# A change to a kernel

A Trainium2 kernel in raw Bass. Each change is traced through the code before it is run; then its result is given, and at the end why.

## The inputs

From the reference program:

~~~python
kernel_name = 'mk_conv_attn_hybrid_d2_conv_nchw128_12ba79'
~~~

The reference program's inputs, by name, type and shape:

~~~text
x: float32 [4, 128, 64, 64]
L0_conv_norm_w: float32 [128]
L0_conv_norm_b: float32 [128]
L0_conv_Wq: float32 [128, 128]
L0_conv_bq: float32 [128]
L0_conv_Wk: float32 [128, 128]
L0_conv_bk: float32 [128]
L0_conv_Wv: float32 [128, 128]
L0_conv_bv: float32 [128]
L0_conv_Wo: float32 [128, 128]
L0_conv_bo: float32 [128]
L1_attn_Wq: float32 [128, 128]
L1_attn_bq: float32 [128]
L1_attn_Wk: float32 [128, 128]
L1_attn_bk: float32 [128]
L1_attn_Wv: float32 [128, 128]
L1_attn_bv: float32 [128]
L1_ffn_router_w: float32 [128, 8]
L1_ffn_router_b: float32 [8]
L1_ffn_expert_w: float32 [8, 128, 128]
L1_ffn_expert_b: float32 [8, 128]
~~~

## The kernel

This version passes the check below. Parts that the changes do not touch are left out, as marked.

~~~python
import concourse.bass as bass
from concourse import mybir
from contextlib import ExitStack
def conv_attn_hybrid_kernel(nc, x, norm_w, norm_b, wq, bq, wk, bk, wv, bv_rows, wo, bo,
                            l1_wqT, l1_bq, l1_wkvT, l1_bkv_rows, router_w, router_b_rows,
                            expert_w, expert_b9, c_ident, c_center, c_mean, c_group, c_sel, c_lower,
                            c_edges, out):
    fp32, bf16, fp16, i32 = mybir.dt.float32, mybir.dt.bfloat16, mybir.dt.float16, mybir.dt.int32
    ALU = mybir.AluOpType
    ACT = mybir.ActivationFunctionType
    AX = mybir.AxisListType
    B, C, N = x.shape
    P = 128
    T = 512
    NCH = N // T
    NALL = B * NCH
    KT = N // P
    KG = 1024
    NG = N // KG
    SLOTS = (T // P) * NG
    HQ = 256
    UNIT = 8
    DELAY = 4
    PV_START = 11
    SIDE_START = 27
    IMG = NCH * SLOTS
    LEAD = 3
    RP, RH = 5, 3
    E = router_w.shape[1]
    GPARTS = 3
    GROW = 32
    GROWS = GPARTS * GROW
    NB = N // 256
    GN_EPS = LN_EPS = 1e-5
    XHAT_MAX = float(4 * N) ** 0.5
    TOP = 32768.0
    PTOP = 16384.0
    RSQRT_SEED = float(0x5F3759DF)
    RSQRT_STEPS = 16
    SETUP_STEPS = 26
    PREP_STEPS = NCH + 23
    GATE_STEPS = 15
    LAG = 4
    GATE_STEP = 8
    KEY_LEAD, QUERY_LEAD = 2, 3
    VALUE_SLOT, STAT_SLOT, GROUP_SLOT, NORM_SLOT = 5, 3, 5, 7
    ctx = ExitStack()
    with ctx:
        def sb(name, shape, dt=fp32):
            return ctx.enter_context(nc.sbuf_tensor(name, shape, dt))
        def pb(name, shape):
            return ctx.enter_context(nc.psum_tensor(name, shape, fp32))
        def sem(name):
            return ctx.enter_context(nc.semaphore(name))
# ... lines 55 to 58 left out
        lower = sb("lower", [P, E * E])
# ... lines 60 to 99 left out
        xt = [sb(f"xt{k}", [P, T]) for k in range(2)]
        y = sb("y", [P, T])
        tsum, nmean, tsq, noff = ([sb(f"{n}{k}", [P, 4]) for k in range(2)] for n in ("tsum", "nmean", "tsq", "noff"))
# ... lines 103 to 109 left out
        t1 = sb("t1", [P, 2, T])
        lg, ex, em, gt, gr = (sb(n, [P, 4, E]) for n in ("lg", "ex", "em", "gt", "gr"))
        lm, es, er = (sb(n, [P, 4]) for n in ("lm", "es", "er"))
        rank = sb("rank", [P, 4, E])
        gparts = sb("gparts", [P, 4, P], bf16)
        gT = sb("gT", [P, T], bf16)
        zg = sb("zg", [P, 2, T])
        osb = zg[:, 0, :]
        ob = sb("ob", [P, T])
        above, equal = (ob[:, i * 4 * E * E:(i + 1) * 4 * E * E].rearrange("p (a n) -> p a n", a=4) for i in range(2))
        psS = pb("psS", [P, 2, KG])
        psO = pb("psO", [P, T])
        ps0 = pb("ps0", [P, T])
        ps1 = pb("ps1", [P, T])
        ps2 = pb("ps2", [P, T])
# ... lines 125 to 132 left out
        q_made, q_high, q_low = sem("q_made"), sem("q_high"), sem("q_low")
# ... lines 134 to 139 left out
        pv_done, heads_copied, layer0_out = (sem(n) for n in ("pv_done", "heads_copied", "layer0_out"))
        tokens_turned, summed, mean_made, squared, rsqrt_step, offset_made, scaled, norm_turned, normed = (
            [sem(f"{n}{k}") for k in range(2)] for n in
            ("tokens_turned", "summed", "mean_made", "squared", "rsqrt_step", "offset_made", "scaled", "norm_turned",
             "normed"))
        l1_q_made, l1_q_stored, l1_kv_made, l1_kv_stored, edges_masked, block_summed, window_added, window_cleared = (
            sem(n) for n in ("l1_q_made", "l1_q_stored", "l1_kv_made", "l1_kv_stored", "edges_masked",
                             "block_summed", "window_added", "window_cleared"))
        window_scaled, attended, t1_ready, logits_made, gate_step, exps_made = (
            sem(n) for n in ("window_scaled", "attended", "t1_ready", "logits_made", "gate_step", "exps_made"))
        gates_turned, gates_stored, gate_spread, gated, expert_done, result_ready, stored = (
            sem(n) for n in ("gates_turned", "gates_stored", "gate_spread", "gated", "expert_done",
                             "result_ready", "stored"))
        block = ctx.enter_context(nc.Block())
# ... lines 154 to 161 left out
        CONSTS = 16 * (len(early) + len(late))
        def first_slot(n):
            return LEAD + SLOTS * n
        def side_slot(n):
            return first_slot(n) + SIDE_START - SLOTS
        SCORE_AT = {first_slot(n) + i: (n, i) for n in range(NALL) for i in range(SLOTS)}
        KEY_AT = {first_slot(NCH * b) - KEY_LEAD + g: (b, g) for b in range(B) for g in range(NG)}
        QUERY_AT = {first_slot(n) - QUERY_LEAD: n for n in range(NALL)}
        VALUE_AT = {first_slot(NCH * b) + VALUE_SLOT + 2 * g: (b, g) for b in range(B) for g in range(NG)}
        PV_AT = {first_slot(n) + PV_START + UNIT * u + s: (n, u, s)
                 for n in range(NALL) for u in range(2) for s in range(UNIT)}
        SIDE_AT = {side_slot(n) + j: (n, j) for n in range(1, NALL + 4) for j in range(SLOTS)}
        RESIDUAL_AT = {first_slot(n) + SIDE_START - 2: n for n in range(NALL)}
        END = side_slot(NALL + 3) + 2
        LOAD_AT = {first_slot(NCH * (b - 1) + t) + (-1 if t else 8): (b, t) for b in range(1, B) for t in range(NCH)}
        STAT_AT = {first_slot(NCH * (b - 1) + t) + (STAT_SLOT if t else 12): (b, t) for b in range(1, B) for t in range(NCH)}
        GROUP_AT = {first_slot(NCH * b - 1) + GROUP_SLOT: b for b in range(1, B)}
        NORM_AT = {first_slot(NCH * b - 1) + NORM_SLOT + t: (b, t) for b in range(1, B) for t in range(NCH)}
        RING = [("group", 0)]
# ... lines 181 to 189 left out
        TURN = {job: r for r, job in enumerate(RING)}
        def bank(kind, i):
            return psS[:, TURN[kind, i] % 2, :]
        def has(n, lag):
            return lag <= n < NALL + lag
        def attend_step(n):
            return 1 if n == NALL + 1 else 13
        def ln1(n, j, after):
            if has(n, 2) and j == attend_step(n) + after:
                return n - 2
            if has(n, 3) and j + SLOTS == attend_step(n - 1) + after:
                return n - 3
            return None
        @block.sync
        def _(sp):
            def load_x(b, t):
                if b:
                    sp.wait_ge(q_made, NCH * (b - 1) + t + 1)
                    sp.wait_ge(v_made, NG * (b - 1) + t // 2 + 1)
                tile = slice(t * T, (t + 1) * T)
                sp.dma_start(h[:, tile], x[bass.ds(b, 1), :, tile].rearrange("a c n -> (a c) n")).then_inc(x_loaded[t], 16)
            def load_residual(n):
                if n >= 2:
                    sp.wait_ge(t1_ready, n - 1)
                c = n % NCH
                sp.dma_start(tt[:, n % 2, :], x[bass.ds(n // NCH, 1), :, c * T:(c + 1) * T].rearrange("a c n -> (a c) n")
                             ).then_inc(residual_loaded, 16)
            def store(m):
                sp.wait_ge(result_ready, m + 1)
                c = m % NCH
                sp.dma_start(out[bass.ds(m // NCH, 1), :, c * T:(c + 1) * T].rearrange("a c n -> (a c) n"),
                             ob[:, :]).then_inc(stored, 16)
            def turn(n, i):
                u, g = i // UNIT, i % NG
                k = SLOTS * n + i
                if i % UNIT == 0 and n:
                    sp.wait_ge(pv_done, UNIT * (2 * (n - 1) + u + 1))
                sp.wait_ge(low_split, k + 1)
                at = (i // NG) % 2 * P
                sp.dma_start_transpose(turned_p[:, u, g, :, at:at + P],
                                       split[:, k % RH, :, :].rearrange("p a n -> p (a n)")).then_inc(turned[k % RH], 16)
            for t in range(NCH):
                load_x(0, t)
            for dst, src in early:
                sp.dma_start(dst, src).then_inc(consts_loaded, 16)
            sp.wait_ge(setup_step, SETUP_STEPS)
            for slot in range(END):
                if slot - DELAY in SCORE_AT:
                    turn(*SCORE_AT[slot - DELAY])
                if slot in LOAD_AT:
                    load_x(*LOAD_AT[slot])
                if slot in SIDE_AT:
                    n, j = SIDE_AT[slot]
                    if j == 1 and has(n, 4):
                        store(n - 4)
                if slot in RESIDUAL_AT:
                    load_residual(RESIDUAL_AT[slot])
            sp.wait_ge(stored, 16 * NALL)
        def rsqrt_seed(eng, s, step, base, k):
            eng.tensor_scalar(s[1].bitcast(i32), s[0].bitcast(i32), 1, None, ALU.logical_shift_right).then_inc(step, 1)
            eng.wait_ge(step, base + k + 1)
            eng.tensor_scalar(s[3].bitcast(i32), s[1].bitcast(i32), -1.0, RSQRT_SEED, ALU.mult, ALU.add).then_inc(step, 1)
            eng.tensor_scalar(s[0], s[0], -0.5, None, ALU.mult).then_inc(step, 1)
            return k + 3
        def rsqrt_newton(eng, s, step, base, k, halves):
            for _ in range(3):
# ... lines 256 to 259 left out
                eng.wait_ge(step, base + k + 2)
                eng.tensor_tensor(s[1], s[2], halves, ALU.add).then_inc(step, 1)
                eng.wait_ge(step, base + k + 3)
                eng.tensor_tensor(s[3], s[3], s[1], ALU.mult).then_inc(step, 1)
# ... lines 264 to 266 left out
        def _(pool):
            nc.gpsimd.memset(ones, 1.0).then_inc(consts_made, 1)
            nc.gpsimd.memset(halves[:, :], 1.5).then_inc(consts_made, 1)
            nc.gpsimd.memset(sel[:, :, :], 0.0).then_inc(consts_made, 1)
            nc.gpsimd.memset(eb_s[:, :], 0.0).then_inc(consts_made, 1)
            def ln_mean(k, m):
                pool.wait_ge(summed[k], m + 1)
                nc.gpsimd.tensor_scalar(nmean[k][:, :], tsum[k][:, :], -1.0 / C, None, ALU.mult).then_inc(mean_made[k], 1)
            def ln_rsqrt(k, m):
                s = [rsm[k][:, i, :] for i in range(4)]
                assert rsqrt_newton(nc.gpsimd, s, rsqrt_step[k], RSQRT_STEPS * m, 4, halves[:, :]) == RSQRT_STEPS
                pool.wait_ge(rsqrt_step[k], RSQRT_STEPS * m + RSQRT_STEPS)
                nc.gpsimd.tensor_tensor(noff[k][:, :], nmean[k][:, :], s[3], ALU.mult).then_inc(offset_made[k], 1)
            def mask_edges(m):
                pool.wait_ge(l1_kv_stored, 2 * m + 2)
                for s in (0, 1):
                    last = nc.gpsimd.tensor_tensor(v3[:, :, 2 * s, :], v3[:, :, 1, :],
                                                   edges[:, s, :].unsqueeze(2).to_broadcast([P, 4, P]), ALU.mult)
                last.then_inc(edges_masked, 1)
            def side(n, j):
                if ln1(n, j, 1) is not None:
                    ln_mean(1, ln1(n, j, 1))
                if ln1(n, j, 3) is not None:
                    ln_rsqrt(1, ln1(n, j, 3))
                if has(n, 1):
                    if j == 1:
                        ln_mean(0, n - 1)
                    if j == 3:
                        ln_rsqrt(0, n - 1)
                    if j == 9:
                        mask_edges(n - 1)
            pool.wait_ge(consts_loaded, CONSTS)
            pool.wait_ge(consts_made, 6)
            for slot in range(END):
                if slot in SIDE_AT:
                    side(*SIDE_AT[slot])
        @block.scalar
        def _(act):
            for dst, src in late:
                act.dma_start(dst, src).then_inc(consts_loaded, 16)
            act.wait_ge(consts_loaded, CONSTS)
            act.wait_ge(consts_made, 4)
            nc.scalar.activation(sel[0:E * GPARTS, :, :].rearrange("p a n -> p (a n)"), self32, ACT.Copy).then_inc(consts_made, 1)
            nc.scalar.activation(identb[:, :], ident[:, :], ACT.Copy).then_inc(consts_made, 1)
            nc.scalar.activation(cabs, cols[:, 0:4], ACT.Abs).then_inc(abs_made, 1)
            for i, src in enumerate((wq_s, wk_s)):
                nc.scalar.activation(wabs[:, i, :], src[:, :], ACT.Abs).then_inc(abs_made, 1)
            act.wait_ge(setup_step, 3)
            nc.scalar.activation(wabs[:, 2, :], wvo_s[:, :], ACT.Abs).then_inc(abs_made, 1)
            act.wait_ge(setup_step, SETUP_STEPS)
            def normalise(b, t):
                if t == 0:
                    act.wait_ge(prep_step, PREP_STEPS * b + PREP_STEPS)
                tile = h[:, t * T:(t + 1) * T]
                nc.scalar.activation(tile, tile, ACT.Identity, bias=gsm[:, 6:7], scale=gsm[:, 5:6]).then_inc(h_ready, 1)
            def key_high(b, g):
                i = NG * b + g
                act.wait_ge(k_made, i + 1)
                nc.scalar.activation(kh[:, g * KG:(g + 1) * KG], bank("keys", i), ACT.Identity, bias=bk_c).then_inc(k_high, 1)
            def query_high(n):
                act.wait_ge(q_made, n + 1)
                nc.scalar.activation(qh[:, n % 2, :], ps1[:, :], ACT.Identity, bias=bq_c).then_inc(q_high, 1)
            def value_high(b, g):
                i = NG * b + g
                act.wait_ge(v_made, i + 1)
                nc.scalar.activation(vh[:, 8 * g:8 * g + 8, :], bank("values", i).rearrange("p (a n) -> p a n", a=8),
                                     ACT.Copy).then_inc(v_high, 1)
            def part_scales(n, i):
                t = (SLOTS * n + i) // NG
                act.wait_ge(max_joined, t + 1)
                nc.scalar.activation(rescale[:, t % 2, :], nb[:, t % 2, :], ACT.Exp, scale=-1.0,
                                     bias=nbm[:, t % 2:t % 2 + 1]).then_inc(parts_scaled, 1)
            def exponentiate(n, i):
                k = SLOTS * n + i
                t, g = k // NG, k % NG
                act.wait_ge(max_taken, k + 1)
                if k >= RP:
                    act.wait_ge(low_split, k - RP + 1)
                nc.scalar.activation(probs[:, k % RP, :], bank("scores", k), ACT.Exp, scale=sc[:, :],
                                     bias=nb[:, t % 2, g:g + 1],
                                     accum_out=rowsum[:, t % 2, g:g + 1]).then_inc(probs_made, 1)
            def split_high(n, i):
                k = SLOTS * n + i
                t, g = k // NG, k % NG
                if g == 0:
                    act.wait_ge(weights_made, t + 1)
                if k >= RH:
                    act.wait_ge(turned[k % RH], 16 * (k // RH))
                nc.scalar.activation(split[:, k % RH, 0, :], probs[:, k % RP, :], ACT.Copy,
                                     scale=weight[:, t % 2, g:g + 1]).then_inc(high_split, 1)
            def copy_heads(n):
                act.wait_ge(pv_done, 2 * UNIT * (n + 1))
                if n >= 3:
                    act.wait_ge(expert_done, E * (n - 3) + E - 1)
                nc.scalar.activation(osb, psO[:, :], ACT.Identity, scale=vsc[:, :], bias=bo_c).then_inc(heads_copied, 1)
            def ln_sums(k, m):
                act.wait_ge(tokens_turned[k], m + 1)
                if m:
                    act.wait_ge(scaled[k], m)
                for u in range(4):
                    part = slice(u * P, (u + 1) * P)
                    last = nc.scalar.activation(xt[k][:, part], ps0[:, part], ACT.Copy, accum_out=tsum[k][:, u:u + 1])
                last.then_inc(summed[k], 1)
            def ln_squares(k, m):
                act.wait_ge(mean_made[k], m + 1)
                for u in range(4):
                    part = slice(u * P, (u + 1) * P)
                    last = nc.scalar.activation(y[:, part], xt[k][:, part], ACT.Square, bias=nmean[k][:, u:u + 1],
                                                accum_out=tsq[k][:, u:u + 1])
                last.then_inc(squared[k], 1)
            def ln_scale(k, m, dst):
                act.wait_ge(offset_made[k], m + 1)
                if k == 1 and m:
                    act.wait_ge(gated, E * m)
                for u in range(4):
                    part = slice(u * P, (u + 1) * P)
                    last = nc.scalar.activation(dst[:, part], xt[k][:, part], ACT.Identity, scale=rsm[k][:, 3, u:u + 1],
                                                bias=noff[k][:, u:u + 1])
                last.then_inc(scaled[k], 1)
            def ln_store(k, m, dst, src):
                act.wait_ge(norm_turned[k], m + 1)
                nc.scalar.activation(dst[:, :], src[:, :], ACT.Copy).then_inc(normed[k], 1)
            def l1_query(m):
                act.wait_ge(l1_q_made, m + 1)
                nc.scalar.activation(q1[:, m % 2, :], ps0[:, :], ACT.Identity, bias=bq1_c).then_inc(l1_q_stored, 1)
            def scale_window(m, tiles_added):
                act.wait_ge(window_added, 4 * tiles_added)
                at = (2 * (m % NCH) + 1) * P
                nc.scalar.activation(mcur[:, :, :].rearrange("p a n -> p (a n)"), mst[:, at:at + 2 * P], ACT.Copy,
                                     scale=float(C) ** -0.5).then_inc(window_scaled, 1)
            def exp_logits(m):
                act.wait_ge(gate_step, GATE_STEPS * m + 3)
                nc.scalar.activation(ex[:, :, :], em[:, :, :], ACT.Exp).then_inc(exps_made, 1)
            def store_gates(m):
                act.wait_ge(gates_turned, m + 1)
                nc.scalar.activation(gT[:, :], ps2[:, 0:T // 2].bitcast(bf16), ACT.Copy).then_inc(gates_stored, 1)
            def side(n, j):
                if has(n, 3):
                    if j == 2:
                        ln_scale(1, n - 3, z)
                    if j == 3:
                        ln_store(1, n - 3, z, ps2)
                    if j == 4:
                        exp_logits(n - 3)
                    if j == GATE_STEP - 1:
                        store_gates(n - 3)
                if has(n, 1):
                    if j == 1:
                        ln_sums(0, n - 1)
                    if j == 2:
                        ln_squares(0, n - 1)
                    if j == 5:
                        ln_scale(0, n - 1, y)
                    if j == 6:
                        ln_store(0, n - 1, y, ps0)
                    if j == 9:
                        l1_query(n - 1)
                if has(n, 2) and j == attend_step(n) - 1:
                    scale_window(n - 2, min(n, NALL))
                if ln1(n, j, 1) is not None:
                    ln_sums(1, ln1(n, j, 1))
                if ln1(n, j, 2) is not None:
                    ln_squares(1, ln1(n, j, 2))
            for t in range(NCH):
                normalise(0, t)
            for slot in range(END):
# ... lines 433 to 452 left out
        def _(dve):
# ... lines 454 to 456 left out
                def link(ins):
                    nonlocal k
                    ins.then_inc(setup_step, 1)
                    k += 1
                    dve.wait_ge(setup_step, k)
# ... lines 462 to 496 left out
            def clear_window(b):
                v.memset(mst[:, 0:2 * P], 0.0).then_inc(window_cleared, 1)
            def prep_chain(b, k0):
                def link(ins):
                    ins.then_inc(prep_step, 1)
                    link.k += 1
                    dve.wait_ge(prep_step, PREP_STEPS * b + link.k)
                link.k = k0
                return link
            def tile_statistics(b, t):
                dve.wait_ge(x_loaded[t], 16 * (b + 1))
                v.bn_stats(bstats[:, t, :], h[:, t * T:(t + 1) * T]).then_inc(prep_step, 1)
# ... lines 509 to 575 left out
            def residual(m):
                dve.wait_ge(heads_copied, m + 1)
                dve.wait_ge(residual_loaded, 16 * (m + 1))
                v.tensor_tensor(tt[:, m % 2, :], osb, tt[:, m % 2, :], ALU.add).then_inc(layer0_out, 1)
            def ln_seed(k, m):
                dve.wait_ge(squared[k], m + 1)
                s = [rsm[k][:, i, :] for i in range(4)]
                v.tensor_scalar(s[0], tsq[k][:, :], 1.0 / C, LN_EPS, ALU.mult, ALU.add).then_inc(rsqrt_step[k], 1)
                dve.wait_ge(rsqrt_step[k], RSQRT_STEPS * m + 1)
                rsqrt_seed(v, s, rsqrt_step[k], RSQRT_STEPS * m, 1)
# ... lines 586 to 592 left out
            def add_windows(m, i):
                dve.wait_ge(block_summed, 2 * m + i + 1)
                if i:
                    dve.wait_ge(window_added, 4 * m + 2)
                elif m % NCH == 0:
                    dve.wait_ge(window_cleared, m // NCH + 1)
                slot = (2 * (m % NCH) + i) * P
                have = mst[:, slot:slot + 2 * P]
                v.tensor_tensor(have, ps0[:, 0:2 * P], have, ALU.add).then_inc(window_added, 1)
                v.tensor_copy(mst[:, slot + 2 * P:slot + 3 * P], ps0[:, 2 * P:3 * P]).then_inc(window_added, 1)
            def l1_residual(m):
                dve.wait_ge(attended, m + 1)
                v.tensor_tensor(t1[:, m % 2, :], ps0[:, :], tt[:, m % 2, :], ALU.add).then_inc(t1_ready, 1)
            def gate_chain(m, k0):
                def link(ins):
                    ins.then_inc(gate_step, 1)
                    link.k += 1
                    dve.wait_ge(gate_step, GATE_STEPS * m + link.k)
                link.k = k0
                return link
            def gate_logits(m):
                dve.wait_ge(logits_made, m + 1)
                link = gate_chain(m, 0)
                link(v.tensor_tensor(lg[:, :, :], ps2[:, 0:4 * E].rearrange("p (a n) -> p a n", a=4),
                                     rb_s[:, :].unsqueeze(1).to_broadcast([P, 4, E]), ALU.add))
                link(v.tensor_reduce(lm[:, :].unsqueeze(2), lg[:, :, :], AX.X, ALU.max))
                v.tensor_tensor(em[:, :, :], lg[:, :, :], lm[:, :].unsqueeze(2).to_broadcast([P, 4, E]),
                                ALU.subtract).then_inc(gate_step, 1)
            def gate_ranks(m):
                if m:
                    dve.wait_ge(stored, 16 * m)
                link = gate_chain(m, 3)
                grid = [P, 4, E, E]
                other, own = lg[:, :, :].unsqueeze(2).to_broadcast(grid), lg[:, :, :].unsqueeze(3).to_broadcast(grid)
                v.tensor_tensor(above[:, :, :].rearrange("p a (e n) -> p a e n", e=E), other, own, ALU.is_gt)
                link(v.tensor_tensor(equal[:, :, :].rearrange("p a (e n) -> p a e n", e=E), other, own, ALU.is_equal))
                link(v.tensor_tensor(equal[:, :, :], equal[:, :, :],
                                     lower[:, :].unsqueeze(1).to_broadcast([P, 4, E * E]), ALU.mult))
                link(v.tensor_tensor(above[:, :, :], above[:, :, :], equal[:, :, :], ALU.add))
                v.tensor_reduce(rank[:, :, :].rearrange("p a n -> p (a n)").unsqueeze(2),
                                above[:, :, :].rearrange("p a (e n) -> p (a e) n", e=E), AX.X,
                                ALU.add).then_inc(gate_step, 1)
            def gate_weights(m):
                dve.wait_ge(exps_made, m + 1)
                dve.wait_ge(gate_step, GATE_STEPS * m + 7)
                link = gate_chain(m, 7)
                link(v.scalar_tensor_tensor(gt[:, :, :], rank[:, :, :], 1.5, ex[:, :, :], ALU.is_lt, ALU.mult))
                link(v.tensor_reduce(es[:, :].unsqueeze(2), gt[:, :, :], AX.X, ALU.add))
                link(v.reciprocal(er[:, :], es[:, :]))
                link(v.tensor_tensor(gt[:, :, :], gt[:, :, :], er[:, :].unsqueeze(2).to_broadcast([P, 4, E]), ALU.mult))
                part = [gparts[:, :, 0:GROWS].rearrange("p a (r n) -> p a r n", n=GROW)[:, :, :, q * E:(q + 1) * E]
                        for q in range(GPARTS)]
                thrice = [P, 4, GPARTS, E]
                link(v.tensor_copy(part[0], gt[:, :, :].unsqueeze(2).to_broadcast(thrice)))
                link(v.tensor_tensor(gr[:, :, :], gt[:, :, :], gparts[:, :, 0:E], ALU.subtract))
                link(v.tensor_copy(part[1], gr[:, :, :].unsqueeze(2).to_broadcast(thrice)))
                v.tensor_tensor(part[2], gr[:, :, :].unsqueeze(2).to_broadcast(thrice),
                                gparts[:, :, E:2 * E].unsqueeze(2).to_broadcast(thrice), ALU.subtract).then_inc(gate_step, 1)
                assert link.k + 1 == GATE_STEPS, link.k
            def gate_input(m, e):
                dve.wait_ge(gate_spread, E * m + e + 1)
                if e >= 2:
                    dve.wait_ge(expert_done, E * m + e - 1)
                v.tensor_tensor(zg[:, e % 2, :], ps2[:, :], z[:, :], ALU.mult).then_inc(gated, 1)
            def result(m):
                dve.wait_ge(expert_done, E * m + E)
                v.tensor_tensor(ob[:, :], ps1[:, :], t1[:, m % 2, :], ALU.add).then_inc(result_ready, 1)
            def side(n, j):
                if has(n, 3) and GATE_STEP <= j < GATE_STEP + E:
                    gate_input(n - 3, j - GATE_STEP)
                if has(n, 4) and j == 0:
                    result(n - 4)
                if has(n, 1):
                    if j == 0:
                        residual(n - 1)
                    if j == 3:
                        ln_seed(0, n - 1)
                    if j in (7, 8):
                        l1_keys_values(n - 1, j - 7)
                    if j in (10, 11):
                        add_windows(n - 1, j - 10)
                if has(n, 3):
                    if j == 4:
                        gate_logits(n - 3)
                    if j == 5:
                        gate_ranks(n - 3)
                    if j == 6:
                        gate_weights(n - 3)
                if has(n, 2) and j == attend_step(n):
                    l1_residual(n - 2)
                if ln1(n, j, 3) is not None:
                    ln_seed(1, ln1(n, j, 3))
            clear_window(0)
            for t in range(NCH):
                tile_statistics(0, t)
# ... lines 688 to 718 left out
        def _(pe):
# ... lines 720 to 750 left out
            def group_statistics(b):
                bank_free("group", b)
                pe.wait_ge(prep_step, PREP_STEPS * b + NCH + 2)
                mm(bank("group", b)[:, 0:2], group[:, :], chst[:, :], start=True, stop=True).then_inc(group_summed, 1)
# ... lines 755 to 762 left out
            def project_queries(n):
                c = n % NCH
                pe.wait_ge(h_ready, NCH * (n // NCH) + c + 1)
                if n > LAG:
                    pe.wait_ge(result_ready, n - LAG)
                mm(ps1[:, :], wq_s[:, :], h[:, c * T:(c + 1) * T], start=True, stop=True).then_inc(q_made, 1)
            def project_values(b, g):
                i = NG * b + g
                bank_free("values", i)
                for u in range(8):
                    at = g * KG + u * P
                    last = mm(bank("values", i)[:, u * P:(u + 1) * P], h[:, at:at + P], wvo_s[:, :], start=True, stop=True)
                last.then_inc(v_made, 1)
            def scores(n, i):
# ... lines 777 to 779 left out
                if i == 0:
                    pe.wait_ge(q_low, n + 1)
                if n % NCH == 0 and i < NG:
                    pe.wait_ge(k_low, NG * (n // NCH) + g + 1)
# ... lines 784 to 809 left out
            def turn_tokens(k, m, src, ready):
                pe.wait_ge(ready, m + 1)
                if k == 0 and m >= 2:
                    pe.wait_ge(summed[1], m - 1)
                for u in range(4):
                    last = nc.tensor.transpose(ps0[:, u * P:(u + 1) * P], src[:, u * P:(u + 1) * P], ident[:, :])
                last.then_inc(tokens_turned[k], 1)
            def turn_norm(k, m, src, dst):
                pe.wait_ge(scaled[k], m + 1)
                if k == 1 and m:
                    pe.wait_ge(gated, E * m)
                for u in range(4):
                    last = nc.tensor.transpose(dst[:, u * P:(u + 1) * P], src[:, u * P:(u + 1) * P], ident[:, :])
                last.then_inc(norm_turned[k], 1)
            def l1_queries(m):
                pe.wait_ge(l1_kv_stored, 2 * m + 2)
                mm(ps0[:, :], wq1_s[:, :], y[:, :], start=True, stop=True).then_inc(l1_q_made, 1)
# ... lines 827 to 834 left out
            def l1_block(m, i):
                pe.wait_ge(edges_masked, m + 1)
                pe.wait_ge(l1_q_stored, m + 1)
                if i:
                    pe.wait_ge(window_added, 4 * m + 2)
                for u in range(2):
                    last = mm(ps0[:, 0:3 * P], k3[:, 2 * i + u, :],
                              v3[:, 2 * i + u, :, :].rearrange("p a n -> p (a n)"), start=(u == 0), stop=(u == 1))
                last.then_inc(block_summed, 1)
            def l1_attend(m):
                pe.wait_ge(window_scaled, m + 1)
                pe.wait_ge(l1_q_stored, m + 1)
                for i in range(2):
                    last = mm(ps0[:, 2 * i * P:2 * (i + 1) * P], mcur[:, i, :], q1[:, m % 2, 2 * i * P:2 * (i + 1) * P],
                              start=True, stop=True)
                last.then_inc(attended, 1)
            def router(m):
                pe.wait_ge(normed[1], m + 1)
                for u in range(4):
                    last = mm(ps2[:, u * E:(u + 1) * E], z[:, u * P:(u + 1) * P], rw_s[:, :], start=True, stop=True)
                last.then_inc(logits_made, 1)
            def turn_gates(m):
                pe.wait_ge(gate_step, GATE_STEPS * m + GATE_STEPS)
                dst = ps2[:, 0:T // 2].bitcast(bf16)
                for u in range(4):
                    last = nc.tensor.transpose(dst[:, u * P:(u + 1) * P], gparts[:, u, :], identb[:, :])
                last.then_inc(gates_turned, 1)
            def expert_bias(m):
                pe.wait_ge(gates_stored, m + 1)
                pe.wait_ge(q_low, min(m + LAG + 1, NALL))
                mm(ps1[:, :], eb_s[:, :], gT[:, :], start=True, stop=False)
            def spread_gate(m, e):
                if e:
                    pe.wait_ge(gated, E * m + e)
                mm(ps2[:, :], sel[:, e, :], gT[:, :], start=True, stop=True).then_inc(gate_spread, 1)
            def expert(m, e):
                pe.wait_ge(gated, E * m + e + 1)
                mm(ps1[:, :], ew_s[:, e, :], zg[:, e % 2, :], start=False, stop=(e == E - 1)).then_inc(expert_done, 1)
            def side(n, j):
                if has(n, 4) and j == 0:
                    expert(n - 4, E - 1)
                if has(n, 3):
                    if j == 3:
                        turn_norm(1, n - 3, z, ps2)
                    if j == 4:
                        router(n - 3)
                    if j == GATE_STEP - 1:
                        turn_gates(n - 3)
                    if j == GATE_STEP:
                        expert_bias(n - 3)
                    if GATE_STEP <= j < GATE_STEP + E:
                        spread_gate(n - 3, j - GATE_STEP)
                    if GATE_STEP < j < GATE_STEP + E:
                        expert(n - 3, j - GATE_STEP - 1)
                if has(n, 1):
                    if j == 1:
                        turn_tokens(0, n - 1, tt[:, (n - 1) % 2, :], layer0_out)
                    if j == 6:
                        turn_norm(0, n - 1, y, ps0)
                    if j in (7, 8):
                        l1_keys_values(n - 1, j - 7)
                    if j == 9:
                        l1_queries(n - 1)
                    if j in (10, 11):
                        l1_block(n - 1, j - 10)
                if has(n, 2) and j == attend_step(n):
                    l1_attend(n - 2)
                if ln1(n, j, 1) is not None:
                    turn_tokens(1, ln1(n, j, 1), t1[:, ln1(n, j, 1) % 2, :], t1_ready)
            group_statistics(0)
            for slot in range(END):
                if slot in SCORE_AT:
# ... lines 907 to 919 left out
def kernel(**inputs):
# ... lines 921 to 923 left out
    def arr(name):
        return np.ascontiguousarray(inputs[name])
    def col(name):
        return arr(name).reshape(-1, 1)
    def rows(a, n=128):
        return np.ascontiguousarray(np.broadcast_to(a.reshape(1, -1), (n, a.size)))
# ... lines 930 to 939 left out
    lower = np.zeros((e, e), f)
    for i in range(e):
        for part in range(3):
# ... lines 943 to 948 left out
    arrays = {
# ... lines 950 to 960 left out
        "expert_b9": np.tile(np.concatenate([np.tile(arr("L1_ffn_expert_b"), (3, 1)), np.zeros((8, 128), f)]), (3, 1)),
# ... lines 962 to 966 left out
    args = [nc.dram_tensor(n, a.shape, mybir.dt.float32, kind="ExternalInput").ap() for n, a in arrays.items()]
    args.append(nc.dram_tensor("out", (b, c, hh * ww), mybir.dt.float32, kind="ExternalOutput").ap())
# ... lines 969 to 972 left out
~~~

## The check

Each version is built for the chip and then run in the instruction-level simulator with its race detector on. The run must end, and the outputs must be finite and agree with the reference within bounds. A version can fail by a data race, a semaphore race, a deadlock, NaN or inf, wrong values, a read of memory that it has not written, or a refusal by the build. The simulator fills memory that was never written with NaN and refuses most reads of bytes that still belong to an earlier tile. The race detector takes semaphore waits and drains, with what follows from them, as order. Queue order serves between TensorE's matmuls and transposes, except in the row-tile case below; on another engine it does not order a compute instruction's write after an earlier compute instruction's read, whatever the distance. It also counts as data races, when nothing orders them, two engines on one PSUM bank and 32-partition quadrant, reads included; two matmuls from different row tiles of one tiling mode into one bank and quadrant; and two Pool instructions in which different Q7 cores both read or both write the same 16 partitions, the cores being counted from each operand's start partition. A wait on an engine's compute instruction covers its earlier compute instructions. Most reads of SBUF or PSUM bytes last written under another tensor's name are refused, padding included.

## Change 1, to the kernel above

~~~diff
--- before.py
+++ after.py
@@ -24,7 +24,7 @@
     PV_START = 11
     SIDE_START = 27
     IMG = NCH * SLOTS
-    LEAD = 3
+    LEAD = 6
     RP, RH = 5, 3
     E = router_w.shape[1]
     GPARTS = 3
@@ -39,11 +39,9 @@
     RSQRT_STEPS = 16
     SETUP_STEPS = 26
     PREP_STEPS = NCH + 23
-    GATE_STEPS = 15
-    LAG = 4
-    GATE_STEP = 8
-    KEY_LEAD, QUERY_LEAD = 2, 3
-    VALUE_SLOT, STAT_SLOT, GROUP_SLOT, NORM_SLOT = 5, 3, 5, 7
+    GATE_STEPS = 7
+    KEY_LEAD, QUERY_LEAD = 2, 6
+    VALUE_SLOT, STAT_SLOT, GROUP_SLOT, NORM_SLOT = 5, 1, 3, 5
     ctx = ExitStack()
     with ctx:
         def sb(name, shape, dt=fp32):
@@ -116,7 +114,7 @@
         zg = sb("zg", [P, 2, T])
         osb = zg[:, 0, :]
         ob = sb("ob", [P, T])
-        above, equal = (ob[:, i * 4 * E * E:(i + 1) * 4 * E * E].rearrange("p (a n) -> p a n", a=4) for i in range(2))
+        above, equal = (y[:, i * 4 * E * E:(i + 1) * 4 * E * E].rearrange("p (a n) -> p a n", a=4) for i in range(2))
         psS = pb("psS", [P, 2, KG])
         psO = pb("psO", [P, T])
         ps0 = pb("ps0", [P, T])
@@ -147,6 +145,8 @@
                              "block_summed", "window_added", "window_cleared"))
         window_scaled, attended, t1_ready, logits_made, gate_step, exps_made = (
             sem(n) for n in ("window_scaled", "attended", "t1_ready", "logits_made", "gate_step", "exps_made"))
+        compared, tie_step, tied, weighed, part_step, parted = (
+            sem(n) for n in ("compared", "tie_step", "tied", "weighed", "part_step", "parted"))
         gates_turned, gates_stored, gate_spread, gated, expert_done, result_ready, stored = (
             sem(n) for n in ("gates_turned", "gates_stored", "gate_spread", "gated", "expert_done",
                              "result_ready", "stored"))
@@ -172,8 +172,8 @@
                  for n in range(NALL) for u in range(2) for s in range(UNIT)}
         SIDE_AT = {side_slot(n) + j: (n, j) for n in range(1, NALL + 4) for j in range(SLOTS)}
         RESIDUAL_AT = {first_slot(n) + SIDE_START - 2: n for n in range(NALL)}
-        END = side_slot(NALL + 3) + 2
-        LOAD_AT = {first_slot(NCH * (b - 1) + t) + (-1 if t else 8): (b, t) for b in range(1, B) for t in range(NCH)}
+        END = side_slot(NALL + 3) + 11
+        LOAD_AT = {first_slot(NCH * (b - 1) + t) + (-4 if t else 8): (b, t) for b in range(1, B) for t in range(NCH)}
         STAT_AT = {first_slot(NCH * (b - 1) + t) + (STAT_SLOT if t else 12): (b, t) for b in range(1, B) for t in range(NCH)}
         GROUP_AT = {first_slot(NCH * b - 1) + GROUP_SLOT: b for b in range(1, B)}
         NORM_AT = {first_slot(NCH * b - 1) + NORM_SLOT + t: (b, t) for b in range(1, B) for t in range(NCH)}
@@ -192,14 +192,6 @@
             return psS[:, TURN[kind, i] % 2, :]
         def has(n, lag):
             return lag <= n < NALL + lag
-        def attend_step(n):
-            return 1 if n == NALL + 1 else 13
-        def ln1(n, j, after):
-            if has(n, 2) and j == attend_step(n) + after:
-                return n - 2
-            if has(n, 3) and j + SLOTS == attend_step(n - 1) + after:
-                return n - 3
-            return None
         @block.sync
         def _(sp):
             def load_x(b, t):
@@ -240,7 +232,7 @@
                     load_x(*LOAD_AT[slot])
                 if slot in SIDE_AT:
                     n, j = SIDE_AT[slot]
-                    if j == 1 and has(n, 4):
+                    if j == 10 and has(n, 4):
                         store(n - 4)
                 if slot in RESIDUAL_AT:
                     load_residual(RESIDUAL_AT[slot])
@@ -283,11 +275,29 @@
                     last = nc.gpsimd.tensor_tensor(v3[:, :, 2 * s, :], v3[:, :, 1, :],
                                                    edges[:, s, :].unsqueeze(2).to_broadcast([P, 4, P]), ALU.mult)
                 last.then_inc(edges_masked, 1)
+            def break_ties(m):
+                pool.wait_ge(compared, m + 1)
+                nc.gpsimd.tensor_tensor(equal[:, :, :], equal[:, :, :],
+                                        lower[:, :].unsqueeze(1).to_broadcast([P, 4, E * E]), ALU.mult).then_inc(tie_step, 1)
+                pool.wait_ge(tie_step, m + 1)
+                nc.gpsimd.tensor_tensor(above[:, :, :], above[:, :, :], equal[:, :, :], ALU.add).then_inc(tied, 1)
+            def gate_parts(m):
+                pool.wait_ge(weighed, m + 1)
+                if m:
+                    pool.wait_ge(gates_turned, m)
+                part = [gparts[:, :, 0:GROWS].rearrange("p a (r n) -> p a r n", n=GROW)[:, :, :, q * E:(q + 1) * E]
+                        for q in range(GPARTS)]
+                thrice = [P, 4, GPARTS, E]
+                nc.gpsimd.tensor_copy(part[0], gt[:, :, :].unsqueeze(2).to_broadcast(thrice)).then_inc(part_step, 1)
+                pool.wait_ge(part_step, 3 * m + 1)
+                nc.gpsimd.tensor_tensor(gr[:, :, :], gt[:, :, :], gparts[:, :, 0:E], ALU.subtract).then_inc(part_step, 1)
+                pool.wait_ge(part_step, 3 * m + 2)
+                nc.gpsimd.tensor_copy(part[1], gr[:, :, :].unsqueeze(2).to_broadcast(thrice)).then_inc(part_step, 1)
+                pool.wait_ge(part_step, 3 * m + 3)
+                nc.gpsimd.tensor_tensor(part[2], gr[:, :, :].unsqueeze(2).to_broadcast(thrice),
+                                        gparts[:, :, E:2 * E].unsqueeze(2).to_broadcast(thrice),
+                                        ALU.subtract).then_inc(parted, 1)
             def side(n, j):
-                if ln1(n, j, 1) is not None:
-                    ln_mean(1, ln1(n, j, 1))
-                if ln1(n, j, 3) is not None:
-                    ln_rsqrt(1, ln1(n, j, 3))
                 if has(n, 1):
                     if j == 1:
                         ln_mean(0, n - 1)
@@ -295,6 +305,15 @@
                         ln_rsqrt(0, n - 1)
                     if j == 9:
                         mask_edges(n - 1)
+                if has(n, 2) and j == 15:
+                    ln_mean(1, n - 2)
+                if has(n, 3):
+                    if j == 5:
+                        ln_rsqrt(1, n - 3)
+                    if j == 11:
+                        break_ties(n - 3)
+                    if j == 13:
+                        gate_parts(n - 3)
             pool.wait_ge(consts_loaded, CONSTS)
             pool.wait_ge(consts_made, 6)
             for slot in range(END):
@@ -356,8 +375,8 @@
                                      scale=weight[:, t % 2, g:g + 1]).then_inc(high_split, 1)
             def copy_heads(n):
                 act.wait_ge(pv_done, 2 * UNIT * (n + 1))
-                if n >= 3:
-                    act.wait_ge(expert_done, E * (n - 3) + E - 1)
+                if n >= 4:
+                    act.wait_ge(expert_done, E * (n - 4) + E - 1)
                 nc.scalar.activation(osb, psO[:, :], ACT.Identity, scale=vsc[:, :], bias=bo_c).then_inc(heads_copied, 1)
             def ln_sums(k, m):
                 act.wait_ge(tokens_turned[k], m + 1)
@@ -367,11 +386,13 @@
                     part = slice(u * P, (u + 1) * P)
                     last = nc.scalar.activation(xt[k][:, part], ps0[:, part], ACT.Copy, accum_out=tsum[k][:, u:u + 1])
                 last.then_inc(summed[k], 1)
-            def ln_squares(k, m):
+            def ln_squares(k, m, dst):
                 act.wait_ge(mean_made[k], m + 1)
+                if k == 1 and m >= 2:
+                    act.wait_ge(stored, 16 * (m - 1))
                 for u in range(4):
                     part = slice(u * P, (u + 1) * P)
-                    last = nc.scalar.activation(y[:, part], xt[k][:, part], ACT.Square, bias=nmean[k][:, u:u + 1],
+                    last = nc.scalar.activation(dst[:, part], xt[k][:, part], ACT.Square, bias=nmean[k][:, u:u + 1],
                                                 accum_out=tsq[k][:, u:u + 1])
                 last.then_inc(squared[k], 1)
             def ln_scale(k, m, dst):
@@ -401,32 +422,33 @@
                 act.wait_ge(gates_turned, m + 1)
                 nc.scalar.activation(gT[:, :], ps2[:, 0:T // 2].bitcast(bf16), ACT.Copy).then_inc(gates_stored, 1)
             def side(n, j):
-                if has(n, 3):
-                    if j == 2:
-                        ln_scale(1, n - 3, z)
-                    if j == 3:
-                        ln_store(1, n - 3, z, ps2)
-                    if j == 4:
-                        exp_logits(n - 3)
-                    if j == GATE_STEP - 1:
-                        store_gates(n - 3)
                 if has(n, 1):
                     if j == 1:
                         ln_sums(0, n - 1)
                     if j == 2:
-                        ln_squares(0, n - 1)
+                        ln_squares(0, n - 1, y)
                     if j == 5:
                         ln_scale(0, n - 1, y)
                     if j == 6:
                         ln_store(0, n - 1, y, ps0)
                     if j == 9:
                         l1_query(n - 1)
-                if has(n, 2) and j == attend_step(n) - 1:
-                    scale_window(n - 2, min(n, NALL))
-                if ln1(n, j, 1) is not None:
-                    ln_sums(1, ln1(n, j, 1))
-                if ln1(n, j, 2) is not None:
-                    ln_squares(1, ln1(n, j, 2))
+                if has(n, 2):
+                    if j == 12:
+                        scale_window(n - 2, min(n, NALL))
+                    if j == 14:
+                        ln_sums(1, n - 2)
+                if has(n, 3):
+                    if j == 3:
+                        ln_squares(1, n - 3, ob)
+                    if j == 8:
+                        ln_scale(1, n - 3, z)
+                    if j == 9:
+                        ln_store(1, n - 3, z, ps2)
+                    if j == 10:
+                        exp_logits(n - 3)
+                    if j == 14:
+                        store_gates(n - 3)
             for t in range(NCH):
                 normalise(0, t)
             for slot in range(END):
@@ -618,53 +640,45 @@
                 link(v.tensor_reduce(lm[:, :].unsqueeze(2), lg[:, :, :], AX.X, ALU.max))
                 v.tensor_tensor(em[:, :, :], lg[:, :, :], lm[:, :].unsqueeze(2).to_broadcast([P, 4, E]),
                                 ALU.subtract).then_inc(gate_step, 1)
-            def gate_ranks(m):
-                if m:
-                    dve.wait_ge(stored, 16 * m)
-                link = gate_chain(m, 3)
+            def gate_compare(m):
+                dve.wait_ge(l1_q_made, min(m + 3, NALL))
                 grid = [P, 4, E, E]
                 other, own = lg[:, :, :].unsqueeze(2).to_broadcast(grid), lg[:, :, :].unsqueeze(3).to_broadcast(grid)
                 v.tensor_tensor(above[:, :, :].rearrange("p a (e n) -> p a e n", e=E), other, own, ALU.is_gt)
-                link(v.tensor_tensor(equal[:, :, :].rearrange("p a (e n) -> p a e n", e=E), other, own, ALU.is_equal))
-                link(v.tensor_tensor(equal[:, :, :], equal[:, :, :],
-                                     lower[:, :].unsqueeze(1).to_broadcast([P, 4, E * E]), ALU.mult))
-                link(v.tensor_tensor(above[:, :, :], above[:, :, :], equal[:, :, :], ALU.add))
-                v.tensor_reduce(rank[:, :, :].rearrange("p a n -> p (a n)").unsqueeze(2),
-                                above[:, :, :].rearrange("p a (e n) -> p (a e) n", e=E), AX.X,
-                                ALU.add).then_inc(gate_step, 1)
+                v.tensor_tensor(equal[:, :, :].rearrange("p a (e n) -> p a e n", e=E), other, own,
+                                ALU.is_equal).then_inc(compared, 1)
             def gate_weights(m):
+                dve.wait_ge(tied, m + 1)
+                link = gate_chain(m, 3)
+                link(v.tensor_reduce(rank[:, :, :].rearrange("p a n -> p (a n)").unsqueeze(2),
+                                     above[:, :, :].rearrange("p a (e n) -> p (a e) n", e=E), AX.X, ALU.add))
                 dve.wait_ge(exps_made, m + 1)
-                dve.wait_ge(gate_step, GATE_STEPS * m + 7)
-                link = gate_chain(m, 7)
                 link(v.scalar_tensor_tensor(gt[:, :, :], rank[:, :, :], 1.5, ex[:, :, :], ALU.is_lt, ALU.mult))
                 link(v.tensor_reduce(es[:, :].unsqueeze(2), gt[:, :, :], AX.X, ALU.add))
                 link(v.reciprocal(er[:, :], es[:, :]))
-                link(v.tensor_tensor(gt[:, :, :], gt[:, :, :], er[:, :].unsqueeze(2).to_broadcast([P, 4, E]), ALU.mult))
-                part = [gparts[:, :, 0:GROWS].rearrange("p a (r n) -> p a r n", n=GROW)[:, :, :, q * E:(q + 1) * E]
-                        for q in range(GPARTS)]
-                thrice = [P, 4, GPARTS, E]
-                link(v.tensor_copy(part[0], gt[:, :, :].unsqueeze(2).to_broadcast(thrice)))
-                link(v.tensor_tensor(gr[:, :, :], gt[:, :, :], gparts[:, :, 0:E], ALU.subtract))
-                link(v.tensor_copy(part[1], gr[:, :, :].unsqueeze(2).to_broadcast(thrice)))
-                v.tensor_tensor(part[2], gr[:, :, :].unsqueeze(2).to_broadcast(thrice),
-                                gparts[:, :, E:2 * E].unsqueeze(2).to_broadcast(thrice), ALU.subtract).then_inc(gate_step, 1)
-                assert link.k + 1 == GATE_STEPS, link.k
+                v.tensor_tensor(gt[:, :, :], gt[:, :, :], er[:, :].unsqueeze(2).to_broadcast([P, 4, E]),
+                                ALU.mult).then_inc(weighed, 1)
+                assert link.k == GATE_STEPS, link.k
             def gate_input(m, e):
                 dve.wait_ge(gate_spread, E * m + e + 1)
+                if e == 0:
+                    dve.wait_ge(layer0_out, min(m + 4, NALL))
                 if e >= 2:
                     dve.wait_ge(expert_done, E * m + e - 1)
                 v.tensor_tensor(zg[:, e % 2, :], ps2[:, :], z[:, :], ALU.mult).then_inc(gated, 1)
             def result(m):
                 dve.wait_ge(expert_done, E * m + E)
+                dve.wait_ge(squared[1], min(m + 2, NALL))
                 v.tensor_tensor(ob[:, :], ps1[:, :], t1[:, m % 2, :], ALU.add).then_inc(result_ready, 1)
             def side(n, j):
-                if has(n, 3) and GATE_STEP <= j < GATE_STEP + E:
-                    gate_input(n - 3, j - GATE_STEP)
-                if has(n, 4) and j == 0:
-                    result(n - 4)
+                if has(n, 1) and j == 0:
+                    residual(n - 1)
+                if has(n, 4):
+                    if j < E:
+                        gate_input(n - 4, j)
+                    if j == 9:
+                        result(n - 4)
                 if has(n, 1):
-                    if j == 0:
-                        residual(n - 1)
                     if j == 3:
                         ln_seed(0, n - 1)
                     if j in (7, 8):
@@ -672,16 +686,16 @@
                     if j in (10, 11):
                         add_windows(n - 1, j - 10)
                 if has(n, 3):
-                    if j == 4:
+                    if j == 5:
+                        ln_seed(1, n - 3)
+                    if j == 10:
                         gate_logits(n - 3)
-                    if j == 5:
-                        gate_ranks(n - 3)
-                    if j == 6:
+                    if j == 11:
+                        gate_compare(n - 3)
+                    if j == 12:
                         gate_weights(n - 3)
-                if has(n, 2) and j == attend_step(n):
+                if has(n, 2) and j == 13:
                     l1_residual(n - 2)
-                if ln1(n, j, 3) is not None:
-                    ln_seed(1, ln1(n, j, 3))
             clear_window(0)
             for t in range(NCH):
                 tile_statistics(0, t)
@@ -763,8 +777,8 @@
             def project_queries(n):
                 c = n % NCH
                 pe.wait_ge(h_ready, NCH * (n // NCH) + c + 1)
-                if n > LAG:
-                    pe.wait_ge(result_ready, n - LAG)
+                if n >= 6:
+                    pe.wait_ge(result_ready, n - 5)
                 mm(ps1[:, :], wq_s[:, :], h[:, c * T:(c + 1) * T], start=True, stop=True).then_inc(q_made, 1)
             def project_values(b, g):
                 i = NG * b + g
@@ -854,14 +868,14 @@
                     last = mm(ps2[:, u * E:(u + 1) * E], z[:, u * P:(u + 1) * P], rw_s[:, :], start=True, stop=True)
                 last.then_inc(logits_made, 1)
             def turn_gates(m):
-                pe.wait_ge(gate_step, GATE_STEPS * m + GATE_STEPS)
+                pe.wait_ge(parted, m + 1)
                 dst = ps2[:, 0:T // 2].bitcast(bf16)
                 for u in range(4):
                     last = nc.tensor.transpose(dst[:, u * P:(u + 1) * P], gparts[:, u, :], identb[:, :])
                 last.then_inc(gates_turned, 1)
             def expert_bias(m):
                 pe.wait_ge(gates_stored, m + 1)
-                pe.wait_ge(q_low, min(m + LAG + 1, NALL))
+                pe.wait_ge(q_low, min(m + 6, NALL))
                 mm(ps1[:, :], eb_s[:, :], gT[:, :], start=True, stop=False)
             def spread_gate(m, e):
                 if e:
@@ -871,21 +885,20 @@
                 pe.wait_ge(gated, E * m + e + 1)
                 mm(ps1[:, :], ew_s[:, e, :], zg[:, e % 2, :], start=False, stop=(e == E - 1)).then_inc(expert_done, 1)
             def side(n, j):
-                if has(n, 4) and j == 0:
-                    expert(n - 4, E - 1)
+                if has(n, 4):
+                    if j == 0:
+                        expert_bias(n - 4)
+                    if j < E:
+                        spread_gate(n - 4, j)
+                    if 1 <= j <= E:
+                        expert(n - 4, j - 1)
                 if has(n, 3):
-                    if j == 3:
+                    if j == 9:
                         turn_norm(1, n - 3, z, ps2)
-                    if j == 4:
+                    if j == 10:
                         router(n - 3)
-                    if j == GATE_STEP - 1:
+                    if j == 14:
                         turn_gates(n - 3)
-                    if j == GATE_STEP:
-                        expert_bias(n - 3)
-                    if GATE_STEP <= j < GATE_STEP + E:
-                        spread_gate(n - 3, j - GATE_STEP)
-                    if GATE_STEP < j < GATE_STEP + E:
-                        expert(n - 3, j - GATE_STEP - 1)
                 if has(n, 1):
                     if j == 1:
                         turn_tokens(0, n - 1, tt[:, (n - 1) % 2, :], layer0_out)
@@ -897,10 +910,11 @@
                         l1_queries(n - 1)
                     if j in (10, 11):
                         l1_block(n - 1, j - 10)
-                if has(n, 2) and j == attend_step(n):
-                    l1_attend(n - 2)
-                if ln1(n, j, 1) is not None:
-                    turn_tokens(1, ln1(n, j, 1), t1[:, ln1(n, j, 1) % 2, :], t1_ready)
+                if has(n, 2):
+                    if j == 13:
+                        l1_attend(n - 2)
+                    if j == 14:
+                        turn_tokens(1, n - 2, t1[:, n % 2, :], t1_ready)
             group_statistics(0)
             for slot in range(END):
                 if slot in SCORE_AT:
~~~

### Trace

1. Hunks in order.
- Constants: `LEAD` 6, `GATE_STEPS` 7, `QUERY_LEAD` 6, `STAT/GROUP/NORM_SLOT` 1/3/5; `LAG` and `GATE_STEP` go.
- `above`, `equal` move from `ob` to `y`.
- Six semaphores are added: `compared`, `tie_step`, `tied`, `weighed`, `part_step`, `parted`.
- `END` gets +11, `LOAD_AT` -4, and `attend_step`/`ln1` are removed. SP stores at j == 10.
- Pool gains `break_ties` (`y`) and `gate_parts` (`gt`, `gr`, `gparts`).
- ACT: `copy_heads` waits on n-4, `ln_squares` takes `dst` (`ob` for k=1) with a `stored` wait, and steps are renumbered.
- DVE: `gate_ranks`, with `wait_ge(stored, 16 * m)`, becomes `gate_compare`; `gate_weights`, `gate_input` and `result` get new waits.
- PE: `ps1` handover counts, `turn_gates` on `parted`, experts in step n at j 0..8, LN1 transpose at j 14.

2. Sizes. `expert_b9` stacks 3E + 8 rows per 32-row group, so E = 8. `attend_step` + 3 wrapping at `SLOTS`, with two units of 8, gives `SLOTS` = 16, NG = 4, NCH = 8. `above` is y[0:256] and `equal` y[256:512], which fits T = 512.

3. Does `y` collide with LN0? At step n, m = n-3. `gate_compare` waits `l1_q_made >= min(m + 3, NALL)`, that is n, so `l1_queries(n-1)` and the earlier PE reads are over. The next ACT write is `ln_squares(0, n, y)` in step n+1. Before it, ACT ran `store_gates(m)`, waiting `gates_turned`, which follows `parted`, `weighed`, and the DVE reduction of `above`. Closed. In the tail, the next compare overwrites `above` after `gate_chain` waits and `equal` after `tied`.

4. Gate counts. `gate_logits` adds 3; reduce, compare-multiply, reduce and reciprocal bring 4 to 7; `link.k == GATE_STEPS` holds. `exp_logits` waits 7m + 3, the `em` write. The next `gt` write is behind `tied` of m+1, a Pool instruction after `gate_parts(m)`, so Pool's reads of `gt` are covered.

5. Pool parts. `part_step` rises by 3 per m, with waits 3m+1, 3m+2, 3m+3. `part[0]` of the next m waits `gates_turned`, so PE and the previous Pool reads are done. The `gr` write waits on 3m+1, which covers the earlier `part[2]` read. Operands are SBUF only and start at partition 0, so each Q7 core stays on its own 16 partitions. The Trainium skill forbids PSUM to GpSimd; none is used. `lower` is loaded before `CONSTS`.

6. `zg` slot 0 as `osb`. `copy_heads(n)` waits `E*(n-4)+7`, the last even expert of m = n-4. `gate_input(m, 0)` waits `layer0_out >= min(m + 4, NALL)`; with m = n-4 this is n, `residual(n-1)`, issued just before on DVE. After the last heads, `result(m-1)` has waited for all experts of m-1. Closed.

7. `ps1`. Query n is projected at first_slot(n)-6, step (n-2, 15). `expert_bias(m)` at (m+4, 0) waits `q_low` m+6, meaning query m+5 at (m+3, 15). Query m+6 at (m+4, 15) waits `result_ready` m+1, issued at (m+4, 9). No cycle, and the bank is handed over both ways.

8. `ps2` and `z`. `ln_scale(1, m)` and `turn_norm` wait `gated >= E*m`, all gate inputs of m-1. Router waits `normed`; `turn_gates` waits `parted`, after the logits were read; `spread_gate` is behind `gates_stored`. Closed.

9. `ps0`. At j 13 `l1_attend(n-2)` waits `window_scaled`, behind `window_added` 4n. At j 14 `t1_ready` covers the DVE read. In step n+1 `turn_tokens(0, n)` waits `summed[1] >= n-1`, which is `ln_sums(1, n-2)`. In step NALL+1, `window_scaled` comes from ACT after `ln_sums(1, NALL-2)`. Closed.

10. `t1`: `result(n-4)` at j 9 reads the half that `l1_residual(n-2)` writes at j 13. DVE waits on its own later increments between them (`window_added` 4m+2, or the gate chain in the tail). Closed.

11. LN1 state. `nmean[1]` is rewritten at (n, 15) after `summed[1]`; ACT reached it past `ln_scale(1, n-3)`, which waited `offset_made`. `xt[1]` waits `scaled`. Closed.

12. Image change. `load_x` at -4 follows the query at -6; statistics at +1, group at +3, normalise at +5..+12; the first query of the new image is at +10 and key at +14. `bank_free` and the ring's construction are left out, so nothing is claimed there.

13. `ob`, middle trip. At (n, 3) `ln_squares(1, m, ob)`, m = n-3, waits `stored >= 16*(m-1)`, so store(m-2) is done. `result(n-4)` at (n, 9) waits `squared[1] >= min(m + 2, NALL)` with m = n-4, that is n-2 = the squares of n-3. So result r follows squares r+1, which waited `stored >= 16*r`: store(r-1) complete. First trip: r = 0 needs no earlier store.

14. `ob`, last trips, NALL left symbolic. r = NALL-2 waits `squared[1] >= NALL`, squares NALL-1, which waited `stored >= 16*(NALL-2)`: store(NALL-3) complete. r = NALL-1 runs at step NALL+3, j 9. Its wait is min(NALL+1, NALL) = NALL, the same squares instruction, which ran at (NALL+2, 3). But store(NALL-2) is issued only at (NALL+2, 10), after `result_ready` NALL-1. Nothing in that chain covers its completion.

15. Is there another path? `expert_done >= E*NALL` leads to `gated`, `gates_stored`, `parted`; none descends from `stored`. `project_queries` has no trip left. `stored` is waited on in the printed code only by `ln_squares` and by SP's final wait. The old line `dve.wait_ge(stored, 16 * m)` in `gate_ranks` covered this trip and is gone. SP issues the last store after the write, so it does not help. DVE therefore overwrites `ob` while the DMA reading result NALL-2 is unordered with it. The Trainium skill says only the full completion increment proves a DMA is done.

16. Effects: the DMA likely finishes in about 2 µs, well before the next result a step later, so values would probably stay right. The detector works on order and not on time. No deadlock or build fault precedes it. The forecast is a data race on `ob` between the DMA of store(NALL-2) and the DVE write of `result(NALL-1)`, present on every schedule.

Verdict before the run: it fails with a data race (chance of passing: 5 in 100).

### Result

The version failed with a data race.

~~~text
RaceCondition: Single-core race (core 0)
WRITE(ob) without proper synchronization with prior op READ(ob) that updates stored to 496, but this WRITE only waited on stored >= 480. The prior op is SDMA packets on HWDGE queue of SP (qSPDynamicHW) engines 0,1,2,3,4,5,6,7,8,9,10,11,12,13,14,15 (#616 on engine 0).
Prior Instruction I-1352 :  SP DMACopy wait:S[result_ready]>=31 out=[dt.float32@out_set+1575936:[[4096, 128], [1, 512]]] in=[dt.float32@ob_set:[[512, 128], [1, 512]]] queue=qSPDynamicHW mode=Copy oob_is_err=True cce_op=AluOpType.bypass single_packet=False ant_dge_precooked=True  update:S[stored]+=16
Current Instruction I-15001 : DVE TensorTensor wait:S[squared1]>=32 out=[dt.float32@ob_set:[[512, 128], [1, 512]]] in=[dt.float32@ps1_set:[[512, 128], [1, 512]], dt.float32@t1_set+512:[[1024, 128], [1, 512]]] op=AluOpType.add  update:S[result_ready]++1
~~~

## Trying a fix

Steps 14 and 15 found this: the write is `result(31)`, NALL being 32, stopped only by `squared1` >= 32, which carries `stored` >= 480; the DMA reading `ob` is store(30), raising `stored` to 496. `result(m)` itself must wait for `16 * m`.

~~~diff
--- before.py
+++ after.py
@@ -670,4 +670,6 @@
                 dve.wait_ge(expert_done, E * m + E)
                 dve.wait_ge(squared[1], min(m + 2, NALL))
+                if m:
+                    dve.wait_ge(stored, 16 * m)
                 v.tensor_tensor(ob[:, :], ps1[:, :], t1[:, m % 2, :], ALU.add).then_inc(result_ready, 1)
             def side(n, j):
~~~

`result(31)` now waits `stored` >= 496, all of store(30). On earlier trips `squared[1]` already implied that count. SP issues store(m-1) fifteen slots before `result(m)`, behind `result_ready` m, so no cycle shows. Store(m) needs `result_ready` m+1, so its increment follows the wait. The clamped waits in `gate_compare`, `gate_input` and `expert_bias` have second chains for the tail. A left-out line remains the small risk. Chance of passing: 94 in 100.

The patched version passed the check.

The run confirms that the wait in `result` orders the write behind `store(30)` in the simulator; the patched version was not run on a chip. It cures the fault, and up to m = 30 adds no order that `squared[1]` did not already bring. It gives up the overlap of the last result write with that store. "stopped only by" is false: `result(31)` also waited `expert_done >= E * m + E`, whose path likewise carried 480.

## Why change 1 failed

The deciding rule is from the DMA page of the Trainium skill: only the full completion increment proves that a DMA's data movement is done. Before the change, `dve.wait_ge(stored, 16 * m)` in `gate_ranks` gave DVE that proof ahead of each result. The hazard is real on a chip, but the last result comes after a whole gate and expert chain, so the transfer has probably ended; corruption there is unclear.

The trace in hindsight. The forecast was right, by the right cause. Steps 13 and 14 decided it and hold.

Step 15 is false where it says of the `expert_done` path "none descends from `stored`". That path runs back through `parted`, `weighed`, `logits_made`, `normed[1]`, `scaled[1]` and `squared[1]` to the squares of NALL-1, which waited `stored >= 16*(NALL-2)`. It is one store short, so the conclusion stands.

Step 16's view that values would stay right is an estimate, not run. Step 12 left `bank_free` and the ring open as left out; the patched version, which has them unchanged, passed, which settles that doubt for the simulator. No second fault showed.

To carry over. When a buffer's reuse is ordered through another stage's wait and the count is clipped with `min(..., NALL)`, work out the last trip: the clipped wait can repeat the previous trip's order and miss the latest DMA read. When a moved block takes a direct wait such as `stored >= 16 * m` with it, list every buffer that wait protected.
